# Key-copy split between ScalarE and VectorE, and the order of softmax, normalisation and bias work in the SELF and CROSS groups

A Trainium2 kernel in raw Bass, reviewed for correctness before it was run.

## The reference

~~~python
import numpy as np
import jax
import jax.numpy as jnp
def _softmax(x, axis=-1):
    return jax.nn.softmax(x, axis=axis)
def _gelu(x):
    return jax.nn.gelu(x, approximate=True)
def _silu(x):
    return jax.nn.silu(x)
def _sigmoid(x):
    return jax.nn.sigmoid(x)
def _layernorm(x, axis=-1, eps=1e-05):
    m = jnp.mean(x, axis=axis, keepdims=True)
    v = jnp.var(x, axis=axis, keepdims=True)
    return (x - m) / jnp.sqrt(v + eps)
def _scatter_add(tgt, idx, src, axis=0):
    return tgt.at[idx].add(src)
def _segment_sum(src, seg, n):
    return jax.ops.segment_sum(src, seg, n)
kernel_name = 'mk_xattn_seq_d2_seqx_r8_9d7c83'
def setup_inputs(seed: int=0):
    np.random.seed(seed)
    _w = jnp.asarray
    def _rec_inputs():
        import jax
        import jax.numpy as jnp
        _rk = jax.random.key(seed)
        x = 7.22e-05 + 1 * jax.random.normal(jax.random.fold_in(_rk, 1), (32, 64, 128), jnp.float32)
        _lenS = 64 - jax.random.randint(jax.random.fold_in(_rk, 7), (32,), 0, max(1, 64 // 4) + 1, jnp.int32)
        _lenS2 = 64 - jax.random.randint(jax.random.fold_in(_rk, 8), (32,), 0, max(1, 64 // 4) + 1, jnp.int32)
        _ctx_768P = jax.random.normal(jax.random.fold_in(_rk, 11), (32, 16, 96), jnp.float32)
        _ctx_768c = jax.random.dirichlet(jax.random.fold_in(_rk, 511), 0.3 * jnp.ones((16,), jnp.float32), (32, 64))
        _ctx_768t = jnp.einsum('bsk,bkd->bsd', _ctx_768c, _ctx_768P)
        _ctx_768t = _ctx_768t * jax.lax.rsqrt(jnp.mean(jnp.square(_ctx_768t)) + 1e-12) * 0.953939
        ctx_768 = 0.000651243 + 0.998673 * (_ctx_768t + 0.3 * jax.random.normal(jax.random.fold_in(_rk, 611), (32, 64, 96), jnp.float32))
        return (x, ctx_768)
    x, ctx_768 = _rec_inputs()
    def _L0_xattn_setup():
        import jax, jax.numpy as jnp
        import numpy as np
        HEADS = 16
        D_HEAD = 64
        EPS = 1e-05
        def _ln(x, g, b):
            m = jnp.mean(x, axis=-1, keepdims=True)
            v = jnp.var(x, axis=-1, keepdims=True)
            return (x - m) * jax.lax.rsqrt(v + EPS) * g + b
        def _attn(xq, xc, Wq, Wk, Wv, Wo, bo):
            B, N, _ = xq.shape
            S = xc.shape[1]
            q = (xq @ Wq).reshape(B, N, HEADS, D_HEAD)
            k = (xc @ Wk).reshape(B, S, HEADS, D_HEAD)
            v = (xc @ Wv).reshape(B, S, HEADS, D_HEAD)
            scale = D_HEAD ** (-0.5)
            scores = jnp.einsum('bnhd,bshd->bhns', q, k) * scale
            attn = jax.nn.softmax(scores, axis=-1)
            out = jnp.einsum('bhns,bshd->bnhd', attn, v).reshape(B, N, HEADS * D_HEAD)
            return out @ Wo + bo
        def _geglu_ff(x, Wp, bp, Wf, bf):
            h = x @ Wp + bp
            a, gate = jnp.split(h, 2, axis=-1)
            return a * jax.nn.gelu(gate, approximate=False) @ Wf + bf
        key = jax.random.key(seed)
        ks = jax.random.split(key, 16)
        dim, ctx, inner, ffin = (128, 96, HEADS * D_HEAD, 4 * 128)
        def w(k, i, o):
            return jax.random.normal(k, (i, o), jnp.float32) * i ** (-0.5)
        inp = {'x': jax.random.normal(ks[0], (4, 256, dim), jnp.float32), 'context': jax.random.normal(ks[1], (4, 77, ctx), jnp.float32), 'Wq1': w(ks[2], dim, inner), 'Wk1': w(ks[3], dim, inner), 'Wv1': w(ks[4], dim, inner), 'Wo1': w(ks[5], inner, dim), 'bo1': jnp.zeros((dim,), jnp.float32), 'Wq2': w(ks[6], dim, inner), 'Wk2': w(ks[7], ctx, inner), 'Wv2': w(ks[8], ctx, inner), 'Wo2': w(ks[9], inner, dim), 'bo2': jnp.zeros((dim,), jnp.float32), 'Wp': w(ks[10], dim, 2 * ffin), 'bp': jnp.zeros((2 * ffin,), jnp.float32), 'Wf': w(ks[11], ffin, dim), 'bf': jnp.zeros((dim,), jnp.float32), 'g1': jnp.ones((dim,), jnp.float32), 'b1': jnp.zeros((dim,), jnp.float32), 'g2': jnp.ones((dim,), jnp.float32), 'b2': jnp.zeros((dim,), jnp.float32), 'g3': jnp.ones((dim,), jnp.float32), 'b3': jnp.zeros((dim,), jnp.float32)}
        return inp
    _L0_xattn_all = _L0_xattn_setup()
    _L0_xattn_in = {k: v for k, v in _L0_xattn_all.items() if k in ('Wq1', 'Wk1', 'Wv1', 'Wo1', 'bo1', 'Wq2', 'Wk2', 'Wv2', 'Wo2', 'bo2', 'Wp', 'bp', 'Wf', 'bf', 'g1', 'b1', 'g2', 'b2', 'g3', 'b3')}
    del _L0_xattn_all
    def _L1_xattn_setup():
        import jax, jax.numpy as jnp
        import numpy as np
        LATENT = 128
        TEXT = 96
        HEADS = 16
        HEAD_DIM = LATENT // HEADS
        SCALE = HEAD_DIM ** (-0.5)
        LN_EPS = 1e-05
        key = jax.random.key(seed)
        ks = jax.random.split(key, 16)
        B, Tx, Txf = (4, 512, 32)
        def lin(k, fan_in, fan_out):
            bound = 1.0 / np.sqrt(fan_in)
            kw, kb = jax.random.split(k)
            W = jax.random.uniform(kw, (fan_in, fan_out), jnp.float32, -bound, bound)
            b = jax.random.uniform(kb, (fan_out,), jnp.float32, -bound, bound)
            return (W, b)
        Wq, bq = lin(ks[0], LATENT, LATENT)
        Wk, bk = lin(ks[1], TEXT, LATENT)
        Wv, bv = lin(ks[2], TEXT, LATENT)
        Wo, bo = lin(ks[3], LATENT, LATENT)
        W1, b1 = lin(ks[4], LATENT, 4 * LATENT)
        W2, b2 = lin(ks[5], 4 * LATENT, LATENT)
        return {'x': jax.random.normal(ks[6], (B, Tx, LATENT), jnp.float32), 'xf': jax.random.normal(ks[7], (B, Txf, TEXT), jnp.float32), 'Wq': Wq, 'bq': bq, 'Wk': Wk, 'bk': bk, 'Wv': Wv, 'bv': bv, 'Wo': Wo, 'bo': bo, 'ln_g': jnp.ones((LATENT,), jnp.float32), 'ln_b': jnp.zeros((LATENT,), jnp.float32), 'W1': W1, 'b1': b1, 'W2': W2, 'b2': b2}
    _L1_xattn_all = _L1_xattn_setup()
    _L1_xattn_in = {k: v for k, v in _L1_xattn_all.items() if k in ('Wq', 'bq', 'Wk', 'bk', 'Wv', 'bv', 'Wo', 'bo', 'ln_g', 'ln_b', 'W1', 'b1', 'W2', 'b2')}
    del _L1_xattn_all
    return {'x': x, 'ctx_768': ctx_768, 'L0_xattn_Wq1': _L0_xattn_in['Wq1'], 'L0_xattn_Wk1': _L0_xattn_in['Wk1'], 'L0_xattn_Wv1': _L0_xattn_in['Wv1'], 'L0_xattn_Wo1': _L0_xattn_in['Wo1'], 'L0_xattn_bo1': _L0_xattn_in['bo1'], 'L0_xattn_Wq2': _L0_xattn_in['Wq2'], 'L0_xattn_Wk2': _L0_xattn_in['Wk2'], 'L0_xattn_Wv2': _L0_xattn_in['Wv2'], 'L0_xattn_Wo2': _L0_xattn_in['Wo2'], 'L0_xattn_bo2': _L0_xattn_in['bo2'], 'L0_xattn_Wp': _L0_xattn_in['Wp'], 'L0_xattn_bp': _L0_xattn_in['bp'], 'L0_xattn_Wf': _L0_xattn_in['Wf'], 'L0_xattn_bf': _L0_xattn_in['bf'], 'L0_xattn_g1': _L0_xattn_in['g1'], 'L0_xattn_b1': _L0_xattn_in['b1'], 'L0_xattn_g2': _L0_xattn_in['g2'], 'L0_xattn_b2': _L0_xattn_in['b2'], 'L0_xattn_g3': _L0_xattn_in['g3'], 'L0_xattn_b3': _L0_xattn_in['b3'], 'L1_xattn_Wq': _L1_xattn_in['Wq'], 'L1_xattn_bq': _L1_xattn_in['bq'], 'L1_xattn_Wk': _L1_xattn_in['Wk'], 'L1_xattn_bk': _L1_xattn_in['bk'], 'L1_xattn_Wv': _L1_xattn_in['Wv'], 'L1_xattn_bv': _L1_xattn_in['bv'], 'L1_xattn_Wo': _L1_xattn_in['Wo'], 'L1_xattn_bo': _L1_xattn_in['bo'], 'L1_xattn_ln_g': _L1_xattn_in['ln_g'], 'L1_xattn_ln_b': _L1_xattn_in['ln_b'], 'L1_xattn_W1': _L1_xattn_in['W1'], 'L1_xattn_b1': _L1_xattn_in['b1'], 'L1_xattn_W2': _L1_xattn_in['W2'], 'L1_xattn_b2': _L1_xattn_in['b2']}
def reference(x, ctx_768, L0_xattn_Wq1, L0_xattn_Wk1, L0_xattn_Wv1, L0_xattn_Wo1, L0_xattn_bo1, L0_xattn_Wq2, L0_xattn_Wk2, L0_xattn_Wv2, L0_xattn_Wo2, L0_xattn_bo2, L0_xattn_Wp, L0_xattn_bp, L0_xattn_Wf, L0_xattn_bf, L0_xattn_g1, L0_xattn_b1, L0_xattn_g2, L0_xattn_b2, L0_xattn_g3, L0_xattn_b3, L1_xattn_Wq, L1_xattn_bq, L1_xattn_Wk, L1_xattn_bk, L1_xattn_Wv, L1_xattn_bv, L1_xattn_Wo, L1_xattn_bo, L1_xattn_ln_g, L1_xattn_ln_b, L1_xattn_W1, L1_xattn_b1, L1_xattn_W2, L1_xattn_b2):
    import jax
    import jax.numpy as jnp
    def _L0_xattn_ref(x, context, Wq1, Wk1, Wv1, Wo1, bo1, Wq2, Wk2, Wv2, Wo2, bo2, Wp, bp, Wf, bf, g1, b1, g2, b2, g3, b3):
        import jax, jax.numpy as jnp
        import numpy as np
        HEADS = 16
        D_HEAD = 64
        EPS = 1e-05
        def _ln(x, g, b):
            m = jnp.mean(x, axis=-1, keepdims=True)
            v = jnp.var(x, axis=-1, keepdims=True)
            return (x - m) * jax.lax.rsqrt(v + EPS) * g + b
        def _attn(xq, xc, Wq, Wk, Wv, Wo, bo):
            B, N, _ = xq.shape
            S = xc.shape[1]
            q = (xq @ Wq).reshape(B, N, HEADS, D_HEAD)
            k = (xc @ Wk).reshape(B, S, HEADS, D_HEAD)
            v = (xc @ Wv).reshape(B, S, HEADS, D_HEAD)
            scale = D_HEAD ** (-0.5)
            scores = jnp.einsum('bnhd,bshd->bhns', q, k) * scale
            attn = jax.nn.softmax(scores, axis=-1)
            out = jnp.einsum('bhns,bshd->bnhd', attn, v).reshape(B, N, HEADS * D_HEAD)
            return out @ Wo + bo
        def _geglu_ff(x, Wp, bp, Wf, bf):
            h = x @ Wp + bp
            a, gate = jnp.split(h, 2, axis=-1)
            return a * jax.nn.gelu(gate, approximate=False) @ Wf + bf
        x = _attn(_ln(x, g1, b1), _ln(x, g1, b1), Wq1, Wk1, Wv1, Wo1, bo1) + x
        x = _attn(_ln(x, g2, b2), context, Wq2, Wk2, Wv2, Wo2, bo2) + x
        x = _geglu_ff(_ln(x, g3, b3), Wp, bp, Wf, bf) + x
        return x
    def _L1_xattn_ref(x, xf, Wq, bq, Wk, bk, Wv, bv, Wo, bo, ln_g, ln_b, W1, b1, W2, b2):
        import jax, jax.numpy as jnp
        import numpy as np
        LATENT = 128
        TEXT = 96
        HEADS = 16
        HEAD_DIM = LATENT // HEADS
        SCALE = HEAD_DIM ** (-0.5)
        LN_EPS = 1e-05
        B, Tx, D = x.shape
        Txf = xf.shape[1]
        q = (x @ Wq + bq).reshape(B, Tx, HEADS, HEAD_DIM).transpose(0, 2, 1, 3)
        k = (xf @ Wk + bk).reshape(B, Txf, HEADS, HEAD_DIM).transpose(0, 2, 1, 3)
        v = (xf @ Wv + bv).reshape(B, Txf, HEADS, HEAD_DIM).transpose(0, 2, 1, 3)
        scores = jnp.einsum('bhqd,bhkd->bhqk', q * SCALE, k)
        probs = jax.nn.softmax(scores, axis=-1)
        attn = jnp.einsum('bhqk,bhkd->bhqd', probs, v)
        out = attn.transpose(0, 2, 1, 3).reshape(B, Tx, D)
        out = out @ Wo + bo
        mu = jnp.mean(out, axis=-1, keepdims=True)
        var = jnp.var(out, axis=-1, keepdims=True)
        h = (out - mu) * jax.lax.rsqrt(var + LN_EPS) * ln_g + ln_b
        h = jax.nn.gelu(h @ W1 + b1, approximate=False)
        ffn = h @ W2 + b2
        out = out + ffn
        return x + out
    x = _L0_xattn_ref(x, ctx_768, L0_xattn_Wq1, L0_xattn_Wk1, L0_xattn_Wv1, L0_xattn_Wo1, L0_xattn_bo1, L0_xattn_Wq2, L0_xattn_Wk2, L0_xattn_Wv2, L0_xattn_Wo2, L0_xattn_bo2, L0_xattn_Wp, L0_xattn_bp, L0_xattn_Wf, L0_xattn_bf, L0_xattn_g1, L0_xattn_b1, L0_xattn_g2, L0_xattn_b2, L0_xattn_g3, L0_xattn_b3)
    x = _L1_xattn_ref(x, ctx_768, L1_xattn_Wq, L1_xattn_bq, L1_xattn_Wk, L1_xattn_bk, L1_xattn_Wv, L1_xattn_bv, L1_xattn_Wo, L1_xattn_bo, L1_xattn_ln_g, L1_xattn_ln_b, L1_xattn_W1, L1_xattn_b1, L1_xattn_W2, L1_xattn_b2)
    return x
_drawn_inputs = setup_inputs
def setup_inputs(seed=0):
    import zlib
    import numpy as np
    out = dict(_drawn_inputs(seed))
    spreads = {'L0_xattn_bo1': (0.0, 0.1),
     'L0_xattn_bo2': (0.0, 0.1),
     'L0_xattn_bp': (0.0, 0.1),
     'L0_xattn_bf': (0.0, 0.1),
     'L0_xattn_g1': (1.0, 0.2),
     'L0_xattn_b1': (0.0, 0.1),
     'L0_xattn_g2': (1.0, 0.2),
     'L0_xattn_b2': (0.0, 0.364),
     'L0_xattn_g3': (1.0, 0.2),
     'L0_xattn_b3': (0.0, 0.1),
     'L1_xattn_ln_g': (1.0, 0.2),
     'L1_xattn_ln_b': (0.0, 0.5)}
    factors = {'L1_xattn_bq': 26.188, 'L1_xattn_bk': 64.0, 'L1_xattn_b1': 4.459, 'L1_xattn_b2': 3.097}
    for name, (base, spread) in spreads.items():
        noise = np.random.default_rng([zlib.crc32(name.encode()), seed]).standard_normal(out[name].shape)
        drawn = base * np.exp(spread * noise) if base else spread * noise
        out[name] = jnp.asarray(drawn.astype(out[name].dtype))
    for name, factor in factors.items():
        out[name] = (out[name] * factor).astype(out[name].dtype)
    return out
~~~

## The kernel before

This version passed the check below.

Parts that the change does not touch are left out, as marked.

~~~python
import concourse.bass as bass
from concourse import mybir
from contextlib import ExitStack
F32 = mybir.dt.float32
F32R = mybir.dt.float32r
ACT = mybir.ActivationFunctionType
ALU = mybir.AluOpType
AX = mybir.AxisListType
B, N, D, C = 32, 64, 128, 96
H, DH = 16, 64
H1 = D // H
FF = 4 * D
EPS = 1e-5
ROWS = 128
TILES = B * N // ROWS
T = 2
GB = T * ROWS // N
GR = T * ROWS
GROUPS = TILES // T
PAIRS = H // 2
BANK = 512
SELF, CROSS, GEGLU, CROSS2, FFN = range(5)
PHASES = 5
WITH_CTX = (CROSS, CROSS2)
K_BY_DVE = (3, 4)
Z_BY_ACT = (0, 1, 2)
def copiers(kind, i):
    if kind in ("fa", "fb"):
        return 1, 1
    if kind == "wt":
        return (1, 0) if i % 2 == 0 else (0, 1)
    if kind == "k":
        return (0, 1) if i in K_BY_DVE else (1, 0)
    if kind == "z":
        return (2, 0) if i in Z_BY_ACT else (1, 1)
    if kind in ("x", "qk", "at", "up1"):
        return 1, 0
    return 0, 1
class Step:
    def __init__(self, phase, first, turn=None, turns=1):
        self.phase, self.first, self.turn, self.turns = phase, first, turn, turns
        self.parity = first % 2
    def ahead(self, k):
        if self.first + k < GROUPS:
            return Step(self.phase, self.first + k, self.turn, self.turns)
        assert self.turn is None
        return Step(self.phase + 1, self.first + k - GROUPS) if self.phase + 1 < PHASES else None
    def before(self):
        return Step(self.phase, self.first - 1, self.turn, self.turns) if self.first > 0 else None
    def at(self, scale, offset=0):
        if self.turn is None:
            return self.first * scale + offset
        return self.turn * (2 * scale) + (self.first * scale + offset)
class Counts:
    def __init__(self):
        self.total, self.value, self.uses, self.start = {}, {}, [], {}
        self.fold(SELF)
        self.x(SELF, 0)
        self.x(SELF, 1)
        self.fold(CROSS)
        self.p(SELF, 0)
        for p in range(PHASES):
            for g in range(GROUPS):
                self.group(p, g)
    def tick(self, name, key, n=1):
        self.total[name] = self.total.get(name, 0) + n
        self.value[(name, *key)] = self.total[name]
    def use(self, kind, p, g, i=0):
        self.tick("full", (kind, p, g, i))
        for name, n in zip(("act", "dve"), copiers("up1" if kind == "up" and p == FFN else kind, i)):
            self.tick(name, (kind, p, g, i), n)
        self.uses.append((kind, p, g, i))
    def fold(self, p):
# ... lines 74 to 99 left out
    def group(self, p, g):
        self.start[("act", p, g)] = self.total["act"]
        self.start[("dve", p, g)] = self.total["dve"]
        self.start[("uses", p, g)] = len(self.uses)
        one, two = Step(p, g).ahead(1), Step(p, g).ahead(2)
# ... lines 105 to 178 left out
def attention_blocks(nc, w, out):
    cnt = Counts()
    ctx = ExitStack()
    with ctx:
        def sb(name, shape, dt=F32):
            return ctx.enter_context(nc.sbuf_tensor(name, shape, dt))
        def ps(name, shape):
            return ctx.enter_context(nc.psum_tensor(name, shape, F32))
        def sem(name):
            return ctx.enter_context(nc.semaphore(name))
# ... lines 189 to 235 left out
        BIAS = 100
        FIRST_VECTORS = {G1: "L0_xattn_g1", B1_: "L0_xattn_b1", BIAS + BO1: "L0_xattn_bo1"}
        VECTORS = {G2: "L0_xattn_g2", B2_: "L0_xattn_b2", G3: "L0_xattn_g3", B3_: "L0_xattn_b3", G4: "L1_xattn_ln_g",
# ... lines 239 to 245 left out
        act = sem("stage_copied_act")
        dve = sem("stage_copied_dve")
        scores = sem("scores")
        maxed = sem("maxed")
# ... lines 250 to 322 left out
        def _(sp):
# ... lines 324 to 366 left out
            def store(step):
                sp.wait_ge(dve, cnt.at("dve", step, kind="down"))
                sp.dma_start(o[:, bass.ds(step.at(T), T), :],
                             row_slice(rows2, step, 0, T).rearrange("p (t d) -> p t d", d=D)).then_inc(stored, 16)
# ... lines 371 to 377 left out
        def _(pe):
# ... lines 379 to 381 left out
            def wait_stage(n, group):
                if group is not None:
                    into = n - cnt.start[("uses", group.phase, group.first)]
                    if into == 2:
                        pe.wait_ge(dve, cnt.start_of("dve", group))
                    if into < 3:
                        return
# ... lines 389 to 393 left out
                if a:
                    pe.wait_ge(act, cnt.at("act", Step(p, g, turn, turns), i, kind=kind))
                if v:
                    pe.wait_ge(dve, cnt.at("dve", Step(p, g, turn, turns), i, kind=kind))
            def three(dst, weights, moving, start=True):
                (wh, wr), (mh, mr) = weights, moving
# ... lines 400 to 402 left out
            def fold(p):
                s0 = Step(p, 0)
                for m, key in enumerate("kqv"):
                    k = C if p == CROSS and key != "q" else D
                    pe.wait_ge(loaded_w[p][key], 16)
                    for c in range(2):
                        n, bank = stage_for("wt", s0, 2 * m + c)
# ... lines 410 to 414 left out
                        last.then_inc(full, 1)
                pe.wait_ge(act, cnt.at("act", s0, 4, kind="wt"))
                pe.wait_ge(dve, cnt.at("dve", s0, 5, kind="wt"))
                k = kdim[p]
                for i in range(4):
# ... lines 420 to 426 left out
                    last.then_inc(full, 1)
                pe.wait_ge(loaded_w[p]["o"], 16)
                for i in range(4):
                    c, e = divmod(i, 2)
# ... lines 431 to 438 left out
            def x_step(s, group):
                n, bank = stage_for("x", s)
                wait_stage(n, group)
                pe.wait_ge(normed, cnt.at("normed", s))
                if s.phase in WITH_CTX:
                    pe.wait_ge(ctx_loaded[s.parity], cnt.at(f"ctx{s.parity}", s))
                    for t in range(T):
                        last = nc.tensor.transpose(bank[0:C, GR + t * ROWS:GR + (t + 1) * ROWS],
# ... lines 447 to 450 left out
                last.then_inc(full, 1)
            def p_step(s, group):
                par = s.parity
                if s.phase != CROSS2:
                    pe.wait_ge(rest, cnt.at("rest", s))
                if s.phase in (SELF, CROSS):
                    k = kdim[s.phase]
                    if s.phase == SELF and group is None:
                        pe.wait_ge(act, cnt.at("act", Step(SELF, 0), 3, kind="fb"))
                        pe.wait_ge(dve, cnt.at("dve", Step(SELF, 0), 3, kind="fb"))
                    for i in range(8):
                        n, bank = stage_for("k", s, i)
# ... lines 463 to 480 left out
                else:
                    if s.turn is None and s.first == 0:
                        pe.wait_ge(rest_w, 1 if s.phase == GEGLU else 2)
                    for i in range(4):
                        n, bank = stage_for("up", s, i)
# ... lines 486 to 494 left out
            def scores_step(s, t):
                if s.phase == CROSS2:
                    pe.wait_ge(masked, cnt.at("masked", s, t))
                stat = (qT if s.phase == CROSS2 else xT)[s.parity]
                for c in range(2):
# ... lines 500 to 513 left out
            def turn_step(s, t):
                if s.phase == CROSS2:
                    pe.wait_ge(exped, cnt.at("exp", s, t))
                else:
                    pe.wait_ge(probs, cnt.at("probs", s, t))
                for c in range(2):
                    for q in range(4):
# ... lines 521 to 524 left out
            def out_step(s, t):
                if t == 0:
                    bank, done = out0p, out0
                else:
                    n, bank = stage_for("out1", s)
                    wait_stage(n, s)
                    done = full
                pe.wait_ge(pt_act, cnt.at("pt_act", s, t))
                if s.phase != CROSS2:
                    pe.wait_ge(pt_dve, cnt.at("pt_dve", s, t))
                for a in range(PAIRS):
                    if s.phase != CROSS2 and a % 4 == 0:
                        i = 4 * t + 2 + a // 4
                        pe.wait_ge(act, cnt.at("act", s, i, kind="z"))
                        pe.wait_ge(dve, cnt.at("dve", s, i, kind="z"))
                    for b in range(2):
                        if s.phase == CROSS2:
# ... lines 542 to 549 left out
            def at_step(s, group):
                n, bank = stage_for("at", s)
                wait_stage(n, group)
                pe.wait_ge(dve, cnt.at("dve", s, kind="out1"))
                for t in range(T):
                    last = nc.tensor.transpose(bank[:, t * ROWS:(t + 1) * ROWS], att[:, t, :], ident[:, :])
                last.then_inc(full, 1)
            def wo_step(s, group):
                n, bank = stage_for("wo", s)
                wait_stage(n, group)
                pe.wait_ge(act, cnt.at("act", s, kind="at"))
                for t in range(T):
                    last = nc.tensor.matmul(bank[:, t * D:(t + 1) * D], attT[:, t * ROWS:(t + 1) * ROWS],
                                            wo1[:, :], start=True, stop=True)
                last.then_inc(full, 1)
            def group(s):
                one, two = s.ahead(1), s.ahead(2)
                pe.wait_ge(act, cnt.start_of("act", s))
                pe.wait_ge(dve, cnt.start_of("dve", s) - 1)
                if s.phase in (SELF, CROSS):
                    scores_step(s, 0)
                    scores_step(s, 1)
                    if one.phase != GEGLU:
                        p_step(one, s)
                    z_step(s, (0, 1, 2))
                    turn_step(s, 0)
# ... lines 576 to 580 left out
                    if one.phase == GEGLU:
                        p_step(one, s)
                    x_step(two, s)
                    out_step(s, 1)
                elif s.phase == CROSS2:
                    before, last = s.before(), one.phase != CROSS2
                    if not last:
                        p_step(one, s)
                    scores_step(s, 1)
                    if before:
                        at_step(before, s)
                    turn_step(s, 0)
                    if before:
                        wo_step(before, s)
                    if not last:
                        x_step(two, s)
                    out_step(s, 0)
                    turn_step(s, 1)
                    if not last:
                        scores_step(one, 0)
                    out_step(s, 1)
                    if last:
                        x_step(two, s)
                        p_step(one, s)
                        at_step(s, s)
                        wo_step(s, s)
                else:
                    if one:
                        p_step(one, s)
                    if two:
                        x_step(two, s)
                    n, bank = stage_for("down", s)
                    wait_stage(n, s)
                    wd = wf if s.phase == GEGLU else w2
                    for t in range(T):
                        for i in range(FF // 128):
                            last = nc.tensor.matmul(bank[:, t * D:(t + 1) * D],
                                                    hid[s.parity][:, i, t * ROWS:(t + 1) * ROWS], wd[:, i, :],
                                                    start=(i == 0), stop=(i == FF // 128 - 1))
                    last.then_inc(full, 1)
                    if one and one.phase == CROSS2:
                        scores_step(one, 0)
            pe.wait_ge(made_ident, 2)
            fold(SELF)
            x_step(Step(SELF, 0), None)
            x_step(Step(SELF, 1), None)
            fold(CROSS)
            p_step(Step(SELF, 0), None)
            pe.wait_ge(loaded_ffn, 16 * 8)
            each_group(pe, group)
        @block.scalar
        def _(sc):
            def copy(dst, s):
                return nc.scalar.activation(dst, s, ACT.Copy)
            def fold(p):
                s0, k = Step(p, 0), kdim[p]
                for m, key in enumerate("kqv"):
                    kk = k if key != "q" else D
                    sc.wait_ge(full, cnt.at("full", s0, 2 * m, kind="wt"))
                    bank = stage[cnt.bank("wt", s0, 2 * m)]
                    copy(turned_w[key][:, 0:4, 0:kk],
                         bank[:, :].rearrange("p (q k) -> p q k", q=4)[:, :, 0:kk]).then_inc(act, 1)
                for kind, dst in (("fa", fold_a[p]), ("fb", fold_b[p])):
                    for i in range(4):
                        c, e = divmod(i, 2)
                        sc.wait_ge(full, cnt.at("full", s0, i, kind=kind))
                        bank = stage[cnt.bank(kind, s0, i)]
                        copy(parts(kind, dst[0], c, e, k),
                             bank[0:k, :].rearrange("p (q d) -> p q d", q=4)).then_inc(act, 1)
            def x_step(s):
                sc.wait_ge(full, cnt.at("full", s, kind="x"))
                bank = stage[cnt.bank("x", s)]
                if s.phase == CROSS2:
                    last = copy(xT[s.parity][:, :], bank[:, 0:GR])
                else:
                    g = {SELF: G1, CROSS: G2, GEGLU: G3, FFN: G4}[s.phase]
                    last = nc.scalar.activation(xT[s.parity][:, :], bank[:, 0:GR], ACT.Identity,
                                                scale=cols[:, g:g + 1], bias=cols[:, g + 1:g + 2])
                if s.phase in WITH_CTX:
                    last = copy(cT[s.parity][:, :], bank[0:C, GR:2 * GR])
                last.then_inc(act, 1)
                if s.phase == CROSS2:
                    return
                k = C if s.phase == CROSS else D
                sc.wait_ge(act, cnt.at("act", s, kind="x"))
                copy(src[s.parity][0][0:k, :], (cT if s.phase == CROSS else xT)[s.parity][:, :]).then_inc(high, 1)
            def p_step(s, which=None):
                par = s.parity
                if s.phase in (SELF, CROSS):
                    for i in which:
                        if i in K_BY_DVE:
                            continue
                        sc.wait_ge(full, cnt.at("full", s, i, kind="k"))
                        copy(*key_copy(s, i)).then_inc(act, 1)
                elif s.phase == CROSS2:
                    sc.wait_ge(full, cnt.at("full", s, kind="qk"))
                    bank = stage[cnt.bank("qk", s)]
                    nc.scalar.activation(qT[par][:, :], bank[:, 0:GR], ACT.Identity, bias=cols[:, BQ:BQ + 1])
                    nc.scalar.activation(kT[par][:, :], bank[:, GR:2 * GR], ACT.Identity,
                                         bias=cols[:, BK:BK + 1]).then_inc(act, 1)
                else:
                    for i in range(4):
                        sc.wait_ge(full, cnt.at("full", s, i, kind="up"))
                        bank = stage[cnt.bank("up", s, i)]
                        if s.phase == GEGLU:
                            if i >= 2:
                                sc.wait_ge(dve, cnt.at("dve", s, i - 2, kind="up"))
                            nc.scalar.activation(ge[i % 2][:, :], bank[:, GR:2 * GR], ACT.Gelu,
                                                 bias=cols[:, BP + 4 + i:BP + 5 + i]).then_inc(gelued, 1)
                        else:
                            nc.scalar.activation(hid[par][:, i, :], bank[:, 0:GR], ACT.Gelu,
                                                 bias=cols[:, BF1 + i:BF1 + i + 1]).then_inc(act, 1)
            def exp_step(s, t):
                sc.wait_ge(shifted, cnt.at("shifted", s, t))
                nc.scalar.activation(pr[t][:, :], pr[t][:, :], ACT.Exp, scale=scale[s.phase]).then_inc(exped, 1)
            def pt_step(s, t):
                banks = 2 if s.phase == CROSS2 else 1
                for c in range(banks):
                    sc.wait_ge(turned, cnt.at("turned", s, t, c))
                    last = copy(pt[t][:, 4 * c:4 * c + 4, :],
                                scp[:, 2 * t + c, :].rearrange("p (q n) -> p q n", q=4))
                last.then_inc(pt_act, 1)
            def z_step(s, banks):
                for i in banks:
                    sc.wait_ge(full, cnt.at("full", s, i, kind="z"))
                    for b in range(2 if i in Z_BY_ACT else 1):
                        copy(*value_copy(s, i, b)).then_inc(act, 1)
            def at_step(s):
                sc.wait_ge(full, cnt.at("full", s, kind="at"))
                copy(attT[:, :], stage[cnt.bank("at", s)][:, 0:GR]).then_inc(act, 1)
            def group(s):
                one, two = s.ahead(1), s.ahead(2)
                if s.phase in (SELF, CROSS):
                    exp_step(s, 0)
                    if one.phase == GEGLU:
                        z_step(s, (0,))
                        exp_step(s, 1)
                        z_step(s, (1, 2))
                    else:
                        p_step(one, range(3))
                        exp_step(s, 1)
                        p_step(one, range(3, 8))
                        z_step(s, (0, 1, 2))
                    pt_step(s, 0)
                    z_step(s, (3, 4, 5, 6))
                    pt_step(s, 1)
                    z_step(s, (7,))
                    if one.phase == GEGLU:
                        p_step(one)
                    x_step(two)
                elif s.phase == CROSS2:
                    before, last = s.before(), one.phase != CROSS2
                    if not last:
                        p_step(one)
                    exp_step(s, 0)
                    if before:
                        at_step(before)
                    pt_step(s, 0)
                    if not last:
                        x_step(two)
                    exp_step(s, 1)
                    pt_step(s, 1)
                    if last:
                        x_step(two)
                        p_step(one)
                        at_step(s)
                else:
                    if one:
                        p_step(one)
                    if two:
                        x_step(two)
            sc.wait_ge(made_ident, 2)
            nc.scalar.activation(seen_act[:, :], ident[:, 0:1], ACT.Exp)
            fold(SELF)
            sc.wait_ge(loaded_first, 16 * len(FIRST_VECTORS))
            x_step(Step(SELF, 0))
            x_step(Step(SELF, 1))
            fold(CROSS)
            p_step(Step(SELF, 0), range(8))
            sc.wait_ge(loaded_ffn, 16 * 8)
            copy(wp_s[0][:, :], wp[:, :]).then_inc(high_w, 1)
            copy(w1_s[0][:, :], w1[:, :]).then_inc(high_w, 1)
            sc.wait_ge(loaded_small, 16 * len(VECTORS))
            each_group(sc, group)
        @block.vector
        def _(ve):
            def fold_turn(p):
                s0, k = Step(p, 0), kdim[p]
                for m, key in enumerate("kqv"):
                    kk = k if key != "q" else D
                    ve.wait_ge(full, cnt.at("full", s0, 2 * m + 1, kind="wt"))
                    bank = stage[cnt.bank("wt", s0, 2 * m + 1)]
                    nc.vector.tensor_copy(turned_w[key][:, 4:8, 0:kk],
                                          bank[:, :].rearrange("p (q k) -> p q k", q=4)[:, :, 0:kk]).then_inc(dve, 1)
            def fold_rest(p, kind, dst):
                s0, k = Step(p, 0), kdim[p]
                for i in range(4):
# ... lines 778 to 780 left out
                    nc.vector.tensor_tensor(parts(kind, dst[1], c, e, k),
                                            bank[0:k, :].rearrange("p (q d) -> p q d", q=4),
                                            parts(kind, dst[0].bitcast(F32), c, e, k), ALU.subtract).then_inc(dve, 1)
            def stats_step(s):
                buf = rows2 if s.phase == FFN else rows
# ... lines 786 to 796 left out
            def norm_step(s):
# ... lines 798 to 806 left out
                last.then_inc(normed, 1)
            def p_step(s, which=range(4)):
                par = s.parity
                if s.phase in (SELF, CROSS):
                    for i in K_BY_DVE:
                        ve.wait_ge(full, cnt.at("full", s, i, kind="k"))
                        nc.vector.tensor_copy(*key_copy(s, i)).then_inc(dve, 1)
                elif s.phase == CROSS2 and which[0] == 0:
                    ve.wait_ge(full, cnt.at("full", s, kind="v"))
                    bank = stage[cnt.bank("v", s)]
                    for t in range(T):
                        for b in range(2):
                            for e in range(2):
# ... lines 820 to 822 left out
                                last = nc.vector.tensor_tensor(
                                    vb[par][64 * e:64 * e + 64, 2 * t + b, :, e * (H1 + 1):e * (H1 + 1) + H1],
                                    v, vv, ALU.add)
                    last.then_inc(dve, 1)
                elif s.phase == GEGLU:
                    for i in which:
                        ve.wait_ge(gelued, cnt.at("gelu", s, i))
                        bank = stage[cnt.bank("up", s, i)]
                        nc.vector.scalar_tensor_tensor(hid[par][:, i, :], bank[:, 0:GR], cols[:, BP + i:BP + i + 1],
                                                       ge[i % 2][:, :], op0=ALU.add, op1=ALU.mult).then_inc(dve, 1)
            def max_step(s, t):
                ve.wait_ge(scores, cnt.at("scores", s, t))
# ... lines 835 to 837 left out
                nc.vector.tensor_tensor(halves(pr[t][:, :]), sc3, mx[:, t, :, None].to_broadcast([ROWS, H, N]),
                                        ALU.subtract).then_inc(shifted, 1)
            def sum_step(s, t):
                ve.wait_ge(exped, cnt.at("exp", s, t))
                nc.vector.tensor_reduce(sm[:, t, :], halves(pr[t][:, :]), AX.X, ALU.add).then_inc(summed, 1)
                ve.wait_ge(summed, cnt.at("sums", s, t))
                nc.vector.reciprocal(rc[:, t, :], sm[:, t, :]).then_inc(recip, 1)
            def z_step(s, banks):
                for i in banks:
                    if i not in Z_BY_ACT:
                        ve.wait_ge(full, cnt.at("full", s, i, kind="z"))
                        nc.vector.tensor_copy(*value_copy(s, i, 1)).then_inc(dve, 1)
            def pt_step(s, t):
                ve.wait_ge(turned, cnt.at("turned", s, t, 1))
                nc.vector.tensor_copy(pt[t][:, 4:8, :],
                                      scp[:, 2 * t + 1, :].rearrange("p (q n) -> p q n", q=4)).then_inc(pt_dve, 1)
            def out_step(s, t):
                if t == 0:
                    ve.wait_ge(out0, cnt.at("out0", s))
                    bank = out0p
                else:
                    ve.wait_ge(full, cnt.at("full", s, kind="out1"))
                    bank = stage[cnt.bank("out1", s)]
                if s.phase == CROSS2:
                    o = bank[:, 0:H * (H1 + 1)].rearrange("p (h v) -> p h v", v=H1 + 1)
                    nc.vector.reciprocal(rc[:, t, :, None], o[:, :, H1:H1 + 1]).then_inc(normr, 1)
                    ve.wait_ge(normr, cnt.at("norm", s, t))
                    last = nc.vector.tensor_tensor(att[:, t, :].rearrange("p (h v) -> p h v", v=H1), o[:, :, 0:H1],
                                                   rc[:, t, :, None].to_broadcast([ROWS, H, H1]), ALU.mult)
                    if t == 1:
                        last.then_inc(dve, 1)
                else:
                    r = row_slice(rows, s, t)
                    last = nc.vector.tensor_tensor(r, bank[:, 0:D], r, ALU.add)
                    if t == 1:
                        last.then_inc(dve, 1)
            def wo_step(s):
                ve.wait_ge(full, cnt.at("full", s, kind="wo"))
                bank = stage[cnt.bank("wo", s)]
                nc.vector.tensor_tensor(row_slice(rows2, s, 0, T).rearrange("p (t d) -> p t d", t=T),
                                        bank[:, 0:GR].rearrange("p (t d) -> p t d", t=T),
                                        bias[:, None, BO3, :].to_broadcast([ROWS, T, D]), ALU.add).then_inc(dve, 1)
            def group(s):
                one, two = s.ahead(1), s.ahead(2)
                if s.phase in (SELF, CROSS):
                    stats_step(two)
                    max_step(s, 0)
                    max_step(s, 1)
                    if one.phase != GEGLU:
                        p_step(one)
                    sum_step(s, 0)
                    norm_step(two)
                    sum_step(s, 1)
                    z_step(s, (0, 1, 2))
                    pt_step(s, 0)
                    z_step(s, (3, 4))
                    out_step(s, 0)
                    z_step(s, (5, 6))
                    pt_step(s, 1)
                    z_step(s, (7,))
                    if one.phase == GEGLU:
                        p_step(one)
                    out_step(s, 1)
                elif s.phase == CROSS2:
                    before, last = s.before(), one.phase != CROSS2
                    max_step(s, 0)
                    if before:
                        out_step(before, 1)
                    if last:
                        max_step(s, 1)
                    if two.phase == FFN:
                        stats_step(two)
                    norm_step(two)
                    if not last:
                        p_step(one)
                        max_step(s, 1)
                    if before:
                        wo_step(before)
                    out_step(s, 0)
                    if last:
                        stats_step(s.ahead(3))
                        out_step(s, 1)
                        wo_step(s)
                else:
                    if s.phase == GEGLU:
                        if two.phase != CROSS2:
                            stats_step(two)
                        p_step(one, (0, 1))
                        norm_step(two)
                        p_step(one, (2, 3))
                    elif two:
                        norm_step(two)
                        if s.ahead(3):
                            stats_step(s.ahead(3))
                    ve.wait_ge(full, cnt.at("full", s, kind="down"))
                    if s.phase == GEGLU:
                        ve.wait_ge(biased, cnt.at("biased", s))
                    else:
                        ve.wait_ge(summed2, cnt.at("summed2", s))
                    bank = stage[cnt.bank("down", s)]
                    r = row_slice(rows if s.phase == GEGLU else rows2, s, 0, T)
                    nc.vector.tensor_tensor(r, bank[:, 0:GR], r, ALU.add).then_inc(dve, 1)
            fold_turn(SELF)
            ve.wait_ge(loaded_rows[0], 16)
# ... lines 942 to 950 left out
            fold_rest(CROSS, "fb", fold_b[CROSS])
            p_step(Step(SELF, 0))
            ve.wait_ge(loaded_rows[1], 48)
            ve.wait_ge(loaded_small, 16 * len(VECTORS))
            each_group(ve, group, tail_ffn=4)
        @block.gpsimd
        def _(gp):
# ... lines 958 to 968 left out
                                    pattern=[[H1, H]], channel_multiplier=-1).then_inc(made_mask, 1)
            for n in range(2):
                nc.gpsimd.memset(vb[n][:, :, :, :], 0.0).then_inc(made_vb, 1)
            gp.wait_ge(made_vb, 2)
            for n in range(2):
                for e in range(2):
                    one = (e + 1) * (H1 + 1) - 1
                    nc.gpsimd.memset(vb[n][64 * e:64 * e + 64, :, :, one:one + 1], 1.0).then_inc(made_vb, 1)
            def rstd_step(s):
                gp.wait_ge(epsed, cnt.at("rstd", s))
                nc.gpsimd.tensor_tensor(rstd[s.parity][:, :], veps[s.parity][:, :], neghalf[:, :], ALU.pow)\
                    .then_inc(rooted, 1)
            def bias_step(s):
                if s.phase == CROSS2:
                    return
                gp.wait_ge(normed, cnt.at("normed", s))
                buf = rows2 if s.phase == FFN else rows
                r = row_slice(buf, s, 0, T)
                r3 = r.rearrange("p (t d) -> p t d", t=T)
                b = {SELF: BO1, CROSS: BO2, GEGLU: BFF, FFN: BLAST}[s.phase]
                nc.gpsimd.tensor_tensor(r3, r3, bias[:, None, b, :].to_broadcast([ROWS, T, D]), ALU.add)\
                    .then_inc(biased, 1)
                if s.phase == FFN:
                    gp.wait_ge(biased, cnt.at("biased", s))
                    nc.gpsimd.tensor_tensor(r, r, row_slice(rows, s, 0, T), ALU.add).then_inc(summed2, 1)
            def rest_step(s):
                if s.phase == CROSS2:
                    return
                k = C if s.phase == CROSS else D
                gp.wait_ge(high, cnt.at("high", s))
                hp, rp = src[s.parity]
                nc.gpsimd.tensor_tensor(rp[0:k, :], (cT if s.phase == CROSS else xT)[s.parity][:, :],
                                        hp.bitcast(F32)[0:k, :], ALU.subtract).then_inc(rest, 1)
            def mask_step(s, group):
                gp.wait_ge(act, cnt.at("act", s, kind="qk"))
                for t in range(T):
                    if group.phase == CROSS2:
                        gp.wait_ge(scores, cnt.at("scores", group, t))
                    for b in (2 * t, 2 * t + 1):
                        last = nc.gpsimd.tensor_tensor(kt[:, b, :, :],
                                                       kT[s.parity][:, None, b * N:(b + 1) * N].to_broadcast([D, H, N]),
                                                       headmask[:, :, None].to_broadcast([D, H, N]), ALU.mult)
                    last.then_inc(masked, 1)
            def group(s):
                one, two = s.ahead(1), s.ahead(2)
                if s.phase != FFN and two.phase != CROSS2:
                    rstd_step(two)
                if s.phase in (SELF, CROSS):
                    bias_step(two)
                    for t in range(T):
                        gp.wait_ge(recip, cnt.at("recip", s, t))
                        nc.gpsimd.tensor_tensor(halves(pr[t][:, :]), halves(pr[t][:, :]),
                                                rc[:, t, :, None].to_broadcast([ROWS, H, N]), ALU.mult).then_inc(probs, 1)
                    rest_step(two)
                else:
                    if one and one.phase == CROSS2:
                        mask_step(one, s)
                    if one is None or one.phase == FFN:
                        three = s.ahead(3)
                        if three:
                            rstd_step(three)
                    if two:
                        rest_step(two)
                        bias_step(two)
            gp.wait_ge(loaded_first, 16 * len(FIRST_VECTORS))
            gp.wait_ge(made_half, 1)
            gp.wait_ge(made_mask, 3)
            gp.wait_ge(made_vb, 6)
            for g in range(2):
                rstd_step(Step(SELF, g))
            for g in range(2):
                bias_step(Step(SELF, g))
                rest_step(Step(SELF, g))
            for n, (whole, s) in enumerate(((wp, wp_s), (w1, w1_s))):
                gp.wait_ge(high_w, n + 1)
                nc.gpsimd.tensor_tensor(s[1][:, :], whole[:, :], s[0].bitcast(F32)[:, :], ALU.subtract).then_inc(rest_w, 1)
            gp.wait_ge(loaded_small, 16 * len(VECTORS))
            each_group(gp, group, tail_ffn=4)
_OUTS = [((B, N, D), "float32")]
def kernel(**inputs):
    import numpy as _np
    import concourse.bacc as _bacc
    from concourse import mybir as _mybir
    from concourse.bass_utils import run_bass_kernel_spmd as _run
    nc = _bacc.Bacc("TRN2", target_bir_lowering=False, num_devices=1)
    arrays, aps = {}, {}
    for name, value in inputs.items():
        a = _np.ascontiguousarray(value)
        arrays[f"in_{name}_dram"] = a
        aps[name] = nc.dram_tensor(f"in_{name}_dram", a.shape, _mybir.dt.from_np(a.dtype), kind="ExternalInput").ap()
    outs = [nc.dram_tensor(f"out_{i}_dram", shape, _mybir.dt.from_np(_np.dtype(dtype)), kind="ExternalOutput").ap()
            for i, (shape, dtype) in enumerate(_OUTS)]
    attention_blocks(nc, aps, outs[0])
    r = _run(nc, [arrays], core_ids=[0])
    return r.results[0]["out_0_dram"]
~~~

## The change

The change shortens the softmax chain in the two folded attention phases. VectorE now finishes the row sums before it normalises the tile two groups ahead. GpSimd scales the probabilities before it adds that tile's bias. The two key copies given to VectorE move from indices 3 and 4 to 4 and 5, so that ScalarE copies four keys before the second exponential. One extra wait before TensorE's group loop covers the last key copy of the preamble.

~~~diff
--- before.py
+++ after.py
@@ -21,9 +21,9 @@
 BANK = 512
 SELF, CROSS, GEGLU, CROSS2, FFN = range(5)
 PHASES = 5
 WITH_CTX = (CROSS, CROSS2)
-K_BY_DVE = (3, 4)
+K_BY_DVE = (4, 5)
 Z_BY_ACT = (0, 1, 2)
 def copiers(kind, i):
     if kind in ("fa", "fb"):
         return 1, 1
@@ -626,8 +626,9 @@
             x_step(Step(SELF, 1), None)
             fold(CROSS)
             p_step(Step(SELF, 0), None)
             pe.wait_ge(loaded_ffn, 16 * 8)
+            pe.wait_ge(dve, cnt.start[("dve", SELF, 0)])
             each_group(pe, group)
         @block.scalar
         def _(sc):
             def copy(dst, s):
@@ -716,11 +717,11 @@
                         z_step(s, (0,))
                         exp_step(s, 1)
                         z_step(s, (1, 2))
                     else:
-                        p_step(one, range(3))
+                        p_step(one, range(4))
                         exp_step(s, 1)
-                        p_step(one, range(3, 8))
+                        p_step(one, range(4, 8))
                         z_step(s, (0, 1, 2))
                     pt_step(s, 0)
                     z_step(s, (3, 4, 5, 6))
                     pt_step(s, 1)
@@ -882,13 +883,13 @@
                 if s.phase in (SELF, CROSS):
                     stats_step(two)
                     max_step(s, 0)
                     max_step(s, 1)
+                    sum_step(s, 0)
                     if one.phase != GEGLU:
                         p_step(one)
-                    sum_step(s, 0)
+                    sum_step(s, 1)
                     norm_step(two)
-                    sum_step(s, 1)
                     z_step(s, (0, 1, 2))
                     pt_step(s, 0)
                     z_step(s, (3, 4))
                     out_step(s, 0)
@@ -1013,13 +1014,13 @@
                 one, two = s.ahead(1), s.ahead(2)
                 if s.phase != FFN and two.phase != CROSS2:
                     rstd_step(two)
                 if s.phase in (SELF, CROSS):
-                    bias_step(two)
                     for t in range(T):
                         gp.wait_ge(recip, cnt.at("recip", s, t))
                         nc.gpsimd.tensor_tensor(halves(pr[t][:, :]), halves(pr[t][:, :]),
                                                 rc[:, t, :, None].to_broadcast([ROWS, H, N]), ALU.mult).then_inc(probs, 1)
+                    bias_step(two)
                     rest_step(two)
                 else:
                     if one and one.phase == CROSS2:
                         mask_step(one, s)
~~~

## The check

The check is the build for the chip, then a run in the instruction-level simulator with its race detector on. The run must end, and the outputs must be finite and agree with the reference within bounds. The ways it can end:

A. it passes
B. a data race: two accesses to the same memory (SBUF, PSUM or DRAM) that nothing orders, a PSUM bank conflict among them
C. a semaphore race: a wait that different increments can meet, or an increment or clear that is not ordered with a wait and can change what the wait sees
D. deadlock or hang: instructions wait on each other for ever, whether the build finds the cycle, the simulator stops, or the run times out
E. NaN or inf turns up in an output or on the way
F. wrong values: finite, but they differ from the reference by more than the check allows
G. a read of memory that was never written or still holds another tile's data, or an access out of bounds
H. the build refuses the kernel: no space, an operand or instruction that the hardware rules do not allow, or a check of the builder such as low-precision accumulation
I. the chip stops the program with an error

## The review, before the run

**Stage banks (most at risk).** `wait_stage` skips its own wait for the first three uses of a group. Those uses rely on `pe.wait_ge(act, cnt.start_of("act", s))`, on `start_of("dve", s) - 1`, and on the full `dve` value at `into == 2`. This implies a rotation of three banks.

Before the change, k6 and k7 reused the banks of k3 and k4, so TensorE had waited for both VectorE key copies by the end of `p_step`. Now k7 covers k4, but k5 is covered only by the next use.

- Steady state: the next use is z0, at `into == 8`. It waits on `uses[n-3]`, which is k5, and `copiers` gives that to `dve`. Safe.
- First group: the last three uses before (SELF, 0) are k5, k6 and k7. The k0 of the next step goes into k5's bank at `into == 0`, and `start - 1` is exactly one tick short of k5. The scores also read the key copied from k5. The new `pe.wait_ge(dve, cnt.start[("dve", SELF, 0)])` closes both. That value is the total after `self.p(SELF, 0)`, and VectorE reaches it in `p_step(Step(SELF, 0))` before its loop.
- Later groups: the tick excluded by `start - 1` is the previous group's `out1`. Both key copies precede it, and `out1` sits in the third bank, which the `into == 2` wait protects.

**Counts.** Keys still give six `act` and two `dve` ticks per group, so loop strides and group starts keep their sizes. ScalarE's order is k0, k1, k2, k3, then k6, k7. VectorE's order is k4, k5, then the z copies, then `out1`. Both follow the use order. The preamble's `range(8)` skips 4 and 5 through `K_BY_DVE`.

**Deadlock.** The new VectorE order is max0, max1, sum0, k4/k5, sum1, norm.

- sum0 needs exp0, which needs only max0.
- k4 and k5 need k1 and k2 copied by ScalarE, which happens right after exp0.
- sum1 needs exp1, which comes after k3's copy. k3 needs only k0's bank free. max1 is already done.
- ScalarE's k7 copy needs TensorE to reuse k4's bank, and VectorE frees that bank without waiting for exp1.
- norm needs `rooted`, and `rstd_step(two)` is still GpSimd's first step.
- GpSimd's probability steps need only `recip`. `bias_step(two)` then needs `normed`, which VectorE reaches without GpSimd's probabilities. `rest_step` follows the x transpose, as before.
- With `one.phase == GEGLU`, exp1 waits for z0, which TensorE issues directly after the scores. No cycle.

**`rows` after moving the bias.** `bias_step(two)` still waits for `normed`, so it follows VectorE's read in `norm_step`. The attention `out_step` has no explicit `biased` wait. It is ordered through GpSimd's later `probs` for that same tile, two groups on, then the turn, `pt` and out matmuls. Swapping steps within the earlier group leaves this intact. GEGLU's down step has its own `biased` wait.

**`pr`, `rc`, `sm`.** Probabilities overwrite `pr[t]` only after `recip`, which follows the sum. The next group's reciprocal into `rc[t]` depends on new scores, and TensorE issues those after turns that waited on `probs`. Safe.

**Score PSUM.** The turn for t = 0 may now start earlier, but `recip` for t = 0 comes after both max steps on VectorE. The t = 1 turn still needs its own `probs`. The Trainium skill's PSUM page makes concurrent engine access to one bank and quadrant an error; the semaphores here still separate the accesses.

**Normalised tile, `rstd`, `src`.** Norm moves later, and TensorE's x transpose still waits for `normed`. `rest_step` still waits for `high`. No reader loses its order.

**Shapes and numerics.** `key_copy(s, i)` is already used by both engines and VectorE already handled an odd and an even index. The arithmetic is only rescheduled. No new buffer or unwritten read appears.

The least trusted place is the preamble-to-first-group boundary, where `start - 1` no longer suffices; the added wait has the right value and place. The omitted `Counts` lines are a smaller doubt, since the reordered steps use separately named counts.

A 93%, B 2.5%, C 0.5%, D 2%, E 0.3%, F 0.8%, G 0.4%, H 0.4%, I 0.1%.

Forecast: A

## The result

The version passed the check.

## An earlier try

An earlier version of this change failed with a data race:

~~~text
RaceCondition: Single-core race (core 0)
READ(kt) without proper synchronization with prior op WRITE(kt) which is DVE instruction #40, but this READ is only synchronized with DVE instructions through #39.
Prior Instruction I-3923 : DVE TensorCopy wait:S[stage_full]>=36 out=[dt.float32@kt_set+640:[[4096, 128], [64, 2], [1024, 4], [1, 64]]] in=[dt.float32@stage2_set:[[512, 128], [1, 512]]]  update:S[stage_copied_dve]++1
Current Instruction I-457 :  PE Matmult out=[dt.float32@scp_set+512:[[2048, 64], [1, 512]]] in=[dt.float32@kt_set+512:[[4096, 128], [1, 512]], dt.float32@xT0_set:[[256, 128], [1, 64]]] start_tensor_calc=True stop_tensor_calc=True tile_size=(128, 64) tile_position=(0, 0) 
~~~

From that version to this one:

~~~diff
--- before.py
+++ after.py
@@ -621,18 +621,19 @@
                     if one and one.phase == CROSS2:
                         scores_step(one, 0)
             pe.wait_ge(made_ident, 2)
             fold(SELF)
             x_step(Step(SELF, 0), None)
             x_step(Step(SELF, 1), None)
             fold(CROSS)
             p_step(Step(SELF, 0), None)
             pe.wait_ge(loaded_ffn, 16 * 8)
+            pe.wait_ge(dve, cnt.start[("dve", SELF, 0)])
             each_group(pe, group)
         @block.scalar
         def _(sc):
             def copy(dst, s):
                 return nc.scalar.activation(dst, s, ACT.Copy)
             def fold(p):
                 s0, k = Step(p, 0), kdim[p]
                 for m, key in enumerate("kqv"):
                     kk = k if key != "q" else D
~~~

## Which parts matter

Each of these was run through the same check:

- the change without its part at lines 25 to 25 (from `K_BY_DVE = (3, 4)`) of the kernel before: passed the check
- the change without its part at lines 630 to 630 (from `each_group(pe, group)`) of the kernel before: failed with a data race ("RaceCondition: Single-core race (core 0) / READ(kt) without proper synchronization with prior op WRITE(kt) which is DVE instruction #40, but this READ is only synchronized with DVE instructions through #39. / Prior Instruction I-3923 : DVE TensorCopy wait:S[stage_full]>=36 out=[dt.float32@kt_set+640:[[4096, 128], [64, 2], [1024, 4], [1, 64]]] in=[dt.float32@stage2_set:[[512, 128], [1, 512]]]  update:S[stage_copied_dve]++1")
- the change without its part at lines 720 to 722 (from `p_step(one, range(3))`) of the kernel before: passed the check

## Why

**The preamble boundary decides this version.** `PE` begins each group with `pe.wait_ge(dve, cnt.start_of("dve", s) - 1)`. That is one short of the `dve` count at the group's start.

With `K_BY_DVE = (4, 5)`, the visible steps before (SELF, 0) count out as follows.
- `full`: each fold has six `wt`, four `fa` and four `fb` uses. Two folds and two `x` uses make 30, so k0 to k7 are 31 to 38 and k5 is 36.
- `dve`: each fold gives 3 + 4 + 4 = 11 ticks, so two give 22. k4 is 23 and k5 is 24.

The group wait is therefore 23, which covers k4 and not k5. The earlier try failed at that copy. Its prior instruction is a `TensorCopy` with `wait:S[stage_full]>=36`, reading `stage2_set` (use index 35, and 35 mod 3 = 2) and writing `kt_set+640`. The matmul reads `kt_set+512` for 512 elements and is synchronized "only ... through #39". The first group's scores were reading a key not yet known to be copied.

`pe.wait_ge(dve, cnt.start[("dve", SELF, 0)])` raises the wait to 24. VectorE reaches 24 in `p_step(Step(SELF, 0))`, before its own loop. `PE` has by then waited for 23, to write k7 into k4's bank, and the k5 copy that follows waits for `full` at 36, which `PE` raised earlier, so the wait cannot hang. Left out, this part alone brings the race back.

**Why the old indices needed no such wait.** With (3, 4), k7 is three uses after k4. `PE` had to wait for k4's copy, the last `dve` tick, before writing k7. The kernel before, with (3, 4) and without the wait, passed. The run that keeps (3, 4) and the other edits passed too, but it still has the wait, so it does not show this. With (4, 5), the next use to land on k5's bank is the next step's k0, after the first scores.

**Later groups.** The three-use rotation puts z0 at `into == 8` on k5's bank, so `PE` waits for k5 within the same group. The tick that `start - 1` leaves out is then `out1`, whose bank is guarded at `into == 2`. The clean run agrees.

**The new softmax order has no cycle.**
- On VectorE, after `stats_step(two)` come both max steps, then `sum_step(s, 0)`, the key copies and `sum_step(s, 1)`.
- On ScalarE, `exp_step(s, 0)` comes first, then k0 to k3, `exp_step(s, 1)`, then k6 and k7.
- VectorE's k4 and k5 need k1's and k2's banks, which ScalarE frees before the second exponential.
- ScalarE's k7 needs k4's bank, but that copy stands after `exp_step(s, 1)`, so nothing waits backwards.

The earlier split, `range(3)` and `range(3, 8)`, also passed. The new split is not needed for correctness.

A nearby slip, not run: if ScalarE copied all its keys before `exp_step(s, 1)` and VectorE ran both sums before the key copies, it would lock. ScalarE would stand at k7, which needs VectorE's k4. VectorE would stand before k4 at `sum_step(s, 1)`, which needs the exponential behind ScalarE's k7.

**GpSimd's bias.** `bias_step(two)` still waits for `normed`, so it follows VectorE's read. The attention `out_step` for that tile depends, through the turn and the output matmul, on `probs` raised two groups later in the same GpSimd stream.

**Not settled.** The VectorE reorder and the GpSimd move were never left out singly. They passed only as parts of whole versions. Lines 74 to 99 of `Counts` and parts of `wait_stage` are not printed, though the tool's 36 and `stage2_set` agree with the count above.

## On a chip

The pass does not show that the new order is faster on a chip; nothing shown measures that. The attention `out_step` has no `biased` wait and relies on a later `probs` from GpSimd; by the Trainium skill's GPSIMD Engine Reference an instruction completes only when all eight cores are done and each core keeps its own partitions, so that reliance looks sound, but no chip run is shown.

## The review in hindsight

The forecast was right, and the step that decided it was the first-group bullet: "`start - 1` is exactly one tick short of k5. The scores also read the key copied from k5." The earlier try failed at exactly that read, and leaving out the added wait reproduces it.

The review also saw why the old indices were safe ("k6 and k7 reused the banks of k3 and k4"), which the pass of the kernel before, without the wait, bears out. It named the preamble boundary as the least trusted place. It left the two ticks without numbers. Counting 22 from the folds, then k4 as 23 and k5 as 24, would have made the claim checkable against the code at once. The deadlock walk holds up: this version ran to the end.

## What to carry to other kernels

When work moves between engines that share a ring of buffers, check which later reuse used to carry the wait for the last copy. Moving the last copy by one index can leave it covered by no reuse before the first read. Check the entry from preamble to loop separately, because a group-start wait that is deliberately one tick short is sound only if the omitted tick is protected elsewhere. Check readers of the copied result as well as the staging buffer: here the reported race was on the destination.
